# A change to a kernel

A Trainium2 kernel in raw Bass. Each change is traced through the code before it is run; then its result is given, and at the end why.

## The inputs

The reference program's inputs, by name, type and shape:

~~~text
x: float32 [32, 64, 256]
ctx_2048: float32 [32, 64, 256]
mask_BxS2_bf1: bool [32, 64]
L0_attn_wq: float32 [256, 256]
L0_attn_bq: float32 [256]
L0_attn_wk: float32 [256, 256]
L0_attn_bk: float32 [256]
L0_attn_wv: float32 [256, 256]
L0_attn_bv: float32 [256]
L0_attn_wo: float32 [256, 256]
L0_attn_bo: float32 [256]
L0_xattn_Wq: float32 [256, 256]
L0_xattn_Wk: float32 [256, 64]
L0_xattn_Wv: float32 [256, 64]
L0_xattn_Wo: float32 [256, 256]
L0_ffn_gate_w: float32 [8, 256]
L0_ffn_w_gate: float32 [8, 256, 176]
L0_ffn_w_up: float32 [8, 256, 176]
L0_ffn_w_down: float32 [8, 176, 256]
L0_ffn_shgate_w: float32 [256]
L0_ffn_shw_gate: float32 [256, 352]
L0_ffn_shw_up: float32 [256, 352]
L0_ffn_shw_down: float32 [352, 256]
~~~

## The kernel

This version passes the check below. Parts that the changes do not touch are left out, as marked.

~~~python
from contextlib import ExitStack
import numpy as np
import concourse.bass as bass
from concourse import mybir
F32 = mybir.dt.float32
U32 = mybir.dt.uint32
I32 = mybir.dt.int32
U8 = mybir.dt.uint8
BF16 = mybir.dt.bfloat16
F32R = mybir.dt.float32r
ALU = mybir.AluOpType
ACT = mybir.ActivationFunctionType
AX = mybir.AxisListType
P = 128
B, S, D = 32, 64, 256
TILES = B * S // P
# ... lines 17 to 19 left out
SEQS = P // S
HALF = HEADS // 2
NE, H = 8, 176
HC = H // 2
HS = 352
HS_LAST = HS - 2 * P
ROUTE = NE + 2
SLOT_TILES = 2 * TILES + NE
W_ROUTE = 0
W_GU = W_ROUTE + KC * ROUTE
W_DOWN = W_GU + NE * KC * 2 * H
W_SHGATE = W_DOWN + NE * 2 * D
W_SHUP = W_SHGATE + KC * HS
W_SHDOWN = W_SHUP + KC * HS
# ... lines 34 to 41 left out
BIG = float(np.finfo(np.float32).max)
def wait(eng, sem, count):
    if isinstance(count, int) and count <= 0:
        return
    eng.wait_ge(sem, count)
# ... lines 47 to 50 left out
def attention_iterations(eng, body, last):
    for t in range(-1, STEADY.start):
        body(t, t % 2)
    with eng.Fori(0, len(STEADY) // 2) as pair:
        t = STEADY.start + 2 * pair
# ... lines 56 to 59 left out
def spread(ap, axis, n):
    shape = list(ap.shape)
    shape[axis] = n
    return ap.broadcast_to(shape)
def build(nc, a, out):
    with ExitStack() as ctx:
        def sb(name, shape, dt=F32):
            return ctx.enter_context(nc.sbuf_tensor(name, shape, dt))
        def sem(name):
            return ctx.enter_context(nc.semaphore(name))
        ident = sb("ident", [P, P])
# ... lines 71 to 76 stand in the diff
        ones8 = sb("ones8", [P, NE])
# ... lines 78 to 84 stand in the diff
        st3 = sb("st3", [P, 6])
        mv3 = sb("mv3", [P, 2])
        neg_mean3 = sb("neg_mean3", [P, 1])
# ... lines 88 to 94 stand in the diff
        nmx = sb("nmx", [P, TILES])
        lgs = sb("lgs", [P, TILES, NE])
        pe8 = sb("pe8", [P, TILES, NE])
# ... lines 98 to 106 left out
        w_choice = sb("w_choice", [P, 2, TILES])
# ... lines 108 to 114 left out
        pos = sb("pos", [P, 2, TILES], U32)
        pos_now = sb("pos_now", [P, 2, 2], U32)
# ... lines 117 to 121 left out
        ge = sb("ge", [1, SLOT_TILES, NE])
        slot_e = sb("slot_e", [1, SLOT_TILES])
        slot_ei = sb("slot_ei", [1, SLOT_TILES], I32)
        sgt = sb("sgt", [P, TILES])
        sg4 = sb("sg4", [P, TILES])
        with ExitStack() as attention:
# ... lines 128 to 144 left out
            mask_u8 = sb_attn("mask_u8", [P, TILES, S], U8)
# ... lines 146 to 157 left out
            kv_bd = sb_attn("kv_bd", [P, SEQS, 2, P + HALF])
# ... lines 159 to 170 left out
            v_bd = sb_attn("v_bd", [P, 2, SEQS * GROUPS, 2, DH + 1])
# ... lines 172 to 175 left out
            alibi = sb_attn("alibi", [P, HEADS * S])
            key_off = sb_attn("key_off", [P, TILES, S])
            bias_t = sb_attn("bias_t", [P, HEADS * S])
            sc = sb_attn("sc", [P, HEADS * S])
            pr = sb_attn("pr", [P, HEADS * S])
            prT = sb_attn("prT", [P, 8, P])
            w_stage = sb_attn("w_stage", [P, 2, W_PART])
        s_th = sb("s_th", [P, HS])
        s_gg = sb("s_gg", [P, HS])
# ... lines 185 to 202 stand in the diff
        EX, EG, EH, ED = 0, 2, 4, 6
        names = """x_first x_rest w_self w_cross const_in ctx_in w_ffn consts_v consts_p
# ... lines 205 to 211 left out
            ln3_st ln3_mv neg_mean_ready ln3_ve ln3_rs ln3_nb ln3_done xT_mm xh_ready xl_ready route_mm logits_ready
            routing lgs_ready pe8_ready sgt_ready sg4_ready hotb_ready rank_mm pos_ready pos_now_ready slots_ready sent0 sent1
            s_x_ready s_xT_mm s_xh_ready s_xl_ready s_gate_mm s_up_mm
# ... lines 215 to 221 stand in the diff
        ctx_d = a["ctx"].rearrange("b s d -> (b s) d")
# ... lines 223 to 229 stand in the diff
        @block.sync
        def _(sp):
            sp.dma_start(x_all[:, 0:2, :], x_d[:, 0:2, :]).then_inc(sm["x_first"], 16)
            sp.dma_start(ident[:, :], a["ident"]).then_inc(sm["const_in"], 16)
# ... lines 234 to 236 left out
            sp.dma_start(bq1[:, :], a["bq"]).then_inc(sm["w_self"], 16)
            sp.dma_start(block_mask[:, :], a["block_mask"]).then_inc(sm["const_in"], 16)
# ... lines 239 to 244 stand in the diff
            sp.dma_start(before[:, :], a["before"]).then_inc(sm["const_in"], 16)
            sp.dma_start(wo[:, :, :], a["wo"]).then_inc(sm["w_self"], 16)
# ... lines 247 to 252 left out
            sp.dma_start(alibi[:, :], a["alibi"]).then_inc(sm["const_in"], 16)
            for s in range(SEQS):
                src = bass.AP(a["mask"].tensor, a["mask"].offset + s * S, [[0, S], [SEQS * S, TILES], [1, S]])
                sp.dma_start(mask_u8[s * S:(s + 1) * S, :, :], src).then_inc(sm["const_in"], 16)
            sp.dma_start(x_all[:, 2:TILES, :], x_d[:, 2:TILES, :]).then_inc(sm["x_rest"], 16)
            sp.wait_ge(sm["zeros_ready"], 1)
            sp.dma_start(xs_d.rearrange("(n p) d -> p n d", p=P),
                         spread(zeros[:, :].rearrange("p (o d) -> p o d", o=1), 1, SLOT_TILES)).then_inc(sm["zeroed"], 16)
            def next_ctx(t):
                sp.wait_ge(sm["xcT_mm"], t)
                sp.dma_start(ctx_sb[:, :], ctx_d[bass.ds(t * P, P), :]).then_inc(sm["ctx_in"], 16)
            def next_weights(c, half):
                wait(sp, sm["w_lo_ready"], c - 1)
                sp.dma_start(w_stage[:, half, :], a["w_ffn"][:, bass.ds(c * W_PART, W_PART)]).then_inc(sm[f"w_part{half}"], 16)
# ... lines 267 to 270 left out
            with sp.Fori(0, W_PARTS // 2 - 1) as pair:
                c = 2 + 2 * pair
# ... lines 273 to 275 left out
                next_weights(c + 1, 1)
            for t in range(W_PARTS + 1, TILES):
# ... lines 278 to 311 stand in the diff
            nc.gpsimd.memset(eps[:, :], LN_EPS).then_inc(sm["consts_p"], 1)
            pool.wait_ge(sm["consts_p"], 2)
# ... lines 314 to 324 left out
            def rstd3(t):
                wait(pool, sm["ln3_rs"], t)
                rstd(mv3[:, 1:2], ve3[:, :], rs3[:, bass.ds(t, 1)], sm["ln3_mv"], sm["ln3_ve"], sm["ln3_rs"], t + 1)
                pool.wait_ge(sm["neg_mean_ready"], t + 1)
                pool.wait_ge(sm["ln3_rs"], t + 1)
                nc.gpsimd.tensor_tensor(nb3[:, bass.ds(t, 1)], neg_mean3[:, :], rs3[:, bass.ds(t, 1)], ALU.mult).then_inc(sm["ln3_nb"], 1)
            def add_bo(t):
                pool.wait_ge(sm["ln1_done"], t + 1)
                xt = x_all[:, bass.ds(t, 1), :].rearrange("p t d -> p (t d)")
                nc.gpsimd.tensor_tensor(xt, xt, bo[:, :], ALU.add).then_inc(sm["xbo_ready"], 1)
            def score_bias(t):
                wait(pool, sm["sc_ready"], t)
                ko = spread(key_off[:, bass.ds(t, 1), :], 1, HEADS)
# ... lines 338 to 340 left out
            def subtract_max(t):
                pool.wait_ge(sm["smax_ready"], t + 1)
                v = sc[:, :].rearrange("p (h k) -> p h k", h=HEADS)
                nc.gpsimd.tensor_tensor(v, v, spread(smax[:, :].rearrange("p (h o) -> p h o", o=1), 2, S),
                                        ALU.subtract).then_inc(sm["sub_ready"], 1)
            def split_low(c, half):
                pool.wait_ge(sm["w_hi_ready"], c + 1)
                cols = bass.ds(c * W_PART, W_PART)
# ... lines 349 to 365 left out
            nc.gpsimd.memset(zeros[:, :], 0.0).then_inc(sm["zeros_ready"], 1)
            rstd1(0)
            pool.wait_ge(sm["w_self"], 16 * W_SELF)
# ... lines 369 to 371 left out
            pool.wait_ge(sm["pos_ready"], 1)
            def send(t, p):
# ... lines 374 to 410 stand in the diff
            def transpose_x(t):
                pe.wait_ge(sm["ln1_done"], t + 1)
                for k in range(KC):
                    mm = T.transpose(ps[:, A0, k * P:(k + 1) * P], xn1[:, k * P:(k + 1) * P], ident[:, :])
                mm.then_inc(sm["xn1T_mm"], 1)
            def project_kv(t):
                pe.wait_ge(sm["xn1T_ready"], t + 1)
                for k in range(KC):
                    mm = T.matmul(ps[:, A2, :], xn1T[:, k, :], wkv[:, k, :], start=(k == 0), stop=(k == KC - 1))
                mm.then_inc(sm["kv_mm"], 1)
            def project_q(t):
                for c in range(KC):
                    for k in range(KC):
                        mm = T.matmul(ps[:, A0, (KC + c) * P:(KC + c + 1) * P], wq[:, k, c * P:(c + 1) * P], xn1T[:, k, :],
                                      start=(k == 0), stop=(k == KC - 1))
                mm.then_inc(sm["q_mm"], 1)
            def key_value(t):
# ... lines 428 to 430 left out
                alone(pe, sm["pe_passed"])
                for s in range(SEQS):
                    rows = slice(s * S, (s + 1) * S)
                    for c in range(2):
                        for j in range(4):
                            g = c * 4 + j
                            mm = T.matmul(ps[32 * j:32 * j + 32, (A2, A1)[s], c * 33:c * 33 + 33],
                                          kf[rows, g * 32:g * 32 + 32], vo[rows, g, :], start=True, stop=True)
                mm.then_inc(sm["kvs_mm"], 1)
            def query_kv(t):
                pe.wait_ge(sm["kvs_ready"], t + 1)
                pe.wait_ge(sm["qf_ready"], t + 1)
                for c in range(2):
                    for s in range(SEQS):
                        mm = T.matmul(ps[s * S:(s + 1) * S, A1, c * (P + HALF):(c + 1) * (P + HALF)],
                                      qf[:, c, s * S:(s + 1) * S], kv_bd[:, s, c, :], start=True, stop=True)
                mm.then_inc(sm["numden_mm"], 1)
            def transpose_o(t):
                pe.wait_ge(sm["o_ready"], t + 1)
                for k in range(KC):
                    mm = T.transpose(ps[:, A1, k * P:(k + 1) * P], o[:, k * P:(k + 1) * P], ident[:, :])
                mm.then_inc(sm["oT_mm"], 1)
            def project_attn(t):
                pe.wait_ge(sm["oT_ready"], t + 1)
                for k in range(KC):
                    mm = T.matmul(ps[:, A1, 0:D], oT[:, k, :], wo[:, k, :], start=(k == 0), stop=(k == KC - 1))
                mm.then_inc(sm["attn_mm"], 1)
            def transpose_xc(t):
                pe.wait_ge(sm["ctx_in"], 16 * (t + 1))
                pe.wait_ge(sm["q1_ready"], 2 * (t + 2 if has(t, 1) else t + 1))
                for k in range(KC):
                    T.transpose(ps[:, A0, (KC + k) * P:(KC + k + 1) * P], ctx_sb[:, k * P:(k + 1) * P], ident[:, :])
                pe.wait_ge(sm["ln2_done"], t + 1)
                for k in range(KC):
                    mm = T.transpose(ps[:, A0, k * P:(k + 1) * P], xn2[:, k * P:(k + 1) * P], ident[:, :])
# ... lines 466 to 481 left out
            def project_q2(t):
                wait(pe, sm["xl_ready"], t - 2)
                for c in range(KC):
                    for k in range(KC):
                        mm = T.matmul(ps[:, B3, c * P:(c + 1) * P], xwq[:, k, c * P:(c + 1) * P], xcT[:, k, :],
                                      start=(k == 0), stop=(k == KC - 1))
                mm.then_inc(sm["q2_mm"], 1)
            def scores(t, c):
                if c == 0:
# ... lines 491 to 495 left out
                    alone(pe, sm["pe_passed"])
                for j in range(4):
                    q = slice(32 * j, 32 * j + 32)
                    for s in range(SEQS):
                        mm = T.matmul(ps[s * S:(s + 1) * S, B0 + j, c * P:(c + 1) * P],
                                      q2T[q, c, s * S:(s + 1) * S], k_bd[q, c, :, s * S:(s + 1) * S],
# ... lines 502 to 504 left out
            def transpose_probs(t):
                pe.wait_ge(sm["exp_ready"], t + 1)
                for b in range(8):
                    mm = T.transpose(ps[:, B0 + b // 4, (b % 4) * P:(b % 4 + 1) * P], pr[:, b * P:(b + 1) * P],
                                     ident[:, :])
                mm.then_inc(sm["prT_mm"], 1)
            def probs_values(t, q):
                pe.wait_ge(sm["prT_ready"], 2 * (t + 1))
                wait(pe, sm["x2_ready"], t)
                alone(pe, sm["pe_passed"])
                for c in range(2):
                    for j in range(4):
                        for s in range(SEQS):
                            col = (c * 4 + j) * 2 * (DH + 1)
                            mm = T.matmul(ps[s * S:(s + 1) * S, A3, col:col + 2 * (DH + 1)],
                                          prT[:, 2 * j + c, s * S:(s + 1) * S],
# ... lines 521 to 523 left out
            def transpose_o2(t):
                pe.wait_ge(sm["o2_ready"], t + 1)
                for k in range(KC):
                    mm = T.transpose(ps[:, A3, k * P:(k + 1) * P], o2[:, k * P:(k + 1) * P], ident[:, :])
                mm.then_inc(sm["o2T_mm"], 1)
            def project_cross(t):
                pe.wait_ge(sm["o2T_ready"], t + 1)
                for k in range(KC):
                    mm = T.matmul(ps[:, A3, 0:D], o2T[:, k, :], xwo[:, k, :], start=(k == 0), stop=(k == KC - 1))
                mm.then_inc(sm["xo_mm"], 1)
            def product(out_ap, hi, lo, rows, cols, first, last):
                for lhs, rhs, st, en in ((hi, w_hi, first, False), (hi, w_lo, False, False), (lo, w_hi, False, last)):
                    mm = T.matmul(out_ap, lhs, rhs[rows, cols], start=st, stop=en)
                return mm
            def transpose_x3(t):
# ... lines 539 to 545 stand in the diff
                pe.wait_ge(sm["vbd_ready"], min(t + 4, TILES) if isinstance(t, int) else t + 4)
                for k in range(KC):
                    mm = product(ps[:, B2, 0:ROUTE], xh[:, 0, k, :], xl[:, 0, k, :], slice(0, P),
# ... lines 549 to 587 left out
            pe.wait_ge(sm["const_in"], 16 * W_CONST)
            pe.wait_ge(sm["w_self"], 16 * W_SELF)
            pe.wait_ge(sm["w_cross"], 16 * W_CROSS)
# ... lines 591 to 595 left out
            def ranks():
                pe.wait_ge(sm["hotb_ready"], 1)
                for r in range(2):
                    T.matmul(ps[:, LG, 0:NE * TILES], before_b[:, :], hot_b[:, r, :], start=(r == 0), stop=(r == 1))
                for r in range(2):
                    mm = T.matmul(ps[:, LG, NE * TILES:2 * NE * TILES], ones_b[:, :], hot_b[:, r, :], start=(r == 0), stop=(r == 1))
                mm.then_inc(sm["rank_mm"], 1)
            def transpose_sx(t, p):
# ... lines 604 to 610 stand in the diff
                wait(pe, sm["s_h_ready"], t - 1)
                for bank, base, done in ((GT, W_SHGATE, "s_gate_mm"), (UP, W_SHUP, "s_up_mm")):
                    for k in range(KC):
# ... lines 614 to 616 left out
            def transpose_sh(t, p):
                pe.wait_ge(sm["s_h_ready"], t + 1)
                wait(pe, sm["s_hl_ready"], t)
                T.transpose(ps[:, HT, 0:P], s_h[:, p, 0:P], ident[:, :])
                T.transpose(ps[:, HT, P:2 * P], s_h[:, p, P:2 * P], ident[:, :])
                T.transpose(ps[0:HS_LAST, HT, 2 * P:3 * P], s_h[:, p, 2 * P:HS], ident[:, :]).then_inc(sm["hT_mm"], 1)
# ... lines 623 to 630 left out
            def shared(t, p, prev, prev2, nxt):
# ... lines 632 to 634 left out
                if prev:
# ... lines 636 to 642 left out
            with pe.Fori(1, TILES // 2 - 1) as pair:
                t = 2 * pair
# ... lines 645 to 653 left out
            def transpose_slots(i, q):
                p = q % 2
                pe.wait_ge(sm[f"xs_in{q}"], 4 * (i - q) + 16)
                wait(pe, sm["e_xl_ready"], i - 1)
                for k in range(KC):
                    mm = T.transpose(ps[:, EX + p, k * P:(k + 1) * P], xs[:, q, k * P:(k + 1) * P], ident[:, :])
                mm.then_inc(sm["e_xT_mm"], 1)
            def gate_up(i, p, e):
                pe.wait_ge(sm["e_xl_ready"], i + 1)
                wait(pe, sm["e_h_ready"], i - 1)
                for k in range(KC):
                    mm = product(ps[:, EG + p, 0:2 * H], xh[:, p, k, :], xl[:, p, k, :], slice(0, P),
                                 bass.ds(e * (KC * 2 * H) + (W_GU + k * 2 * H), 2 * H), k == 0, k == KC - 1)
# ... lines 667 to 673 left out
            def expert_down(i, p, e):
                pe.wait_ge(sm["e_hl_ready"], i + 1)
                wait(pe, sm["e_y_ready"], i - 1)
# ... lines 677 to 679 left out
                mm.then_inc(sm["e_down_mm"], 1)
# ... lines 681 to 685 left out
            for i in range(SLOT_TILES + 2):
                p = i % 2
                if i < SLOT_TILES:
                    expert[i] = expert_of(i)
                    gate_up(i, p, expert[i])
                if 1 <= i <= SLOT_TILES:
                    transpose_h(i - 1, 1 - p)
                if i + 2 < SLOT_TILES:
# ... lines 694 to 697 left out
        def _(act):
            A = nc.scalar
            def k_exp(t):
                act.wait_ge(sm["k1_ready"], t + 1)
                wait(act, sm["kf_ready"], t)
                A.activation(ke[:, :], k1[:, :], ACT.Exp, bias=minus_one[:, :]).then_inc(sm["ke_ready"], 1)
            def q_exp(t):
                act.wait_ge(sm["q_mm"], t + 1)
                wait(act, sm["qf_ready"], t)
                for c in range(KC):
                    A.activation(q1[:, c, :], ps[:, A0, (KC + c) * P:(KC + c + 1) * P], ACT.Identity,
                                 bias=bq1[:, c:c + 1]).then_inc(sm["q1_ready"], 1)
                act.wait_ge(sm["q1_ready"], 2 * (t + 1))
                A.activation(qe[:, :, :], q1[:, :, :], ACT.Exp, bias=minus_one[:, :]).then_inc(sm["qe_ready"], 1)
            def copy_xcT(t):
                act.wait_ge(sm["xcT_mm"], t + 1)
                wait(act, sm["q2_mm"], t)
                A.activation(xcT[:, :, :].rearrange("p c t -> p (c t)"), ps[:, A0, :], ACT.Copy).then_inc(sm["xcT_ready"], 1)
            def copy_prT(t):
                act.wait_ge(sm["prT_mm"], t + 1)
                wait(act, sm["pv_mm"], t)
                for b in range(2):
                    A.activation(prT[:, 4 * b:4 * b + 4, :].rearrange("p c t -> p (c t)"), ps[:, B0 + b, :],
                                 ACT.Copy).then_inc(sm["prT_ready"], 1)
            def scale_q2(t):
                act.wait_ge(sm["q2_mm"], t + 1)
                wait(act, sm["scores_mm"], t)
                A.activation(q2T[:, :, :].rearrange("p c t -> p (c t)"), ps[:, B3, 0:D], ACT.Copy,
                             scale=DH ** -0.5).then_inc(sm["q2T_ready"], 1)
            def copy_oT(t):
                act.wait_ge(sm["oT_mm"], t + 1)
                wait(act, sm["attn_mm"], t)
                A.activation(oT[:, :, :].rearrange("p c t -> p (c t)"), ps[:, A1, 0:D], ACT.Copy).then_inc(sm["oT_ready"], 1)
            def copy_o2T(t):
                act.wait_ge(sm["o2T_mm"], t + 1)
                wait(act, sm["xo_mm"], t)
                A.activation(o2T[:, :, :].rearrange("p c t -> p (c t)"), ps[:, A3, 0:D], ACT.Copy).then_inc(sm["o2T_ready"], 1)
            def copy_xn1T(t):
                act.wait_ge(sm["xn1T_mm"], t + 1)
                wait(act, sm["q_mm"], t)
                A.activation(xn1T[:, :, :].rearrange("p c t -> p (c t)"), ps[:, A0, 0:D], ACT.Copy).then_inc(sm["xn1T_ready"], 1)
            def score_exp(t):
                act.wait_ge(sm["sub_ready"], t + 1)
                wait(act, sm["prT_mm"], t)
                A.activation(pr[:, :], sc[:, :], ACT.Exp).then_inc(sm["exp_ready"], 1)
# ... lines 743 to 750 stand in the diff
                wait(act, sm["route_mm"], t)
                A.activation(xh[:, 0, :, :].rearrange("p c t -> p (c t)"), ps[:, B3, 0:D], ACT.Copy).then_inc(sm["xh_ready"], 1)
# ... lines 753 to 759 stand in the diff
                if has(t, 1):
                    copy_xn1T(t + 1)
# ... lines 762 to 781 left out
            act.wait_ge(sm["consts_v"], 4)
            attention_iterations(act, body, TILES + 4)
# ... lines 784 to 790 stand in the diff
                A.activation(xh[:, p, :, :].rearrange("p c t -> p (c t)"), ps[:, TX, 0:D], ACT.Copy).then_inc(sm["s_xh_ready"], 1)
            def shared_tanh(t, p):
                act.wait_ge(sm["s_gate_mm"], t + 1)
                wait(act, sm["s_gg_ready"], t)
                A.activation(s_th[:, :], ps[:, GT + p, 0:HS], ACT.Tanh, scale=0.5).then_inc(sm["s_th_ready"], 1)
            def sh_high(t, p):
                act.wait_ge(sm["hT_mm"], t + 1)
                wait(act, sm["s_down_mm"], t - 1)
                A.activation(s_hh[:, p, 0:2, :].rearrange("p c t -> p (c t)"), ps[:, HT, 0:2 * P], ACT.Copy)
                A.activation(s_hh[0:HS_LAST, p, 2, :], ps[0:HS_LAST, HT, 2 * P:3 * P], ACT.Copy).then_inc(sm["s_hh_ready"], 1)
            def shared(t, p, prev, nxt, nxt2):
# ... lines 802 to 804 left out
                if prev:
                    sh_high(t - 1, 1 - p)
                if nxt2:
# ... lines 808 to 814 left out
            A.activation(sgt[:, :], lg[:, :, NE:NE + 1].rearrange("p t o -> p (t o)"), ACT.Tanh, scale=0.5).then_inc(sm["sgt_ready"], 1)
            act.wait_ge(sm["lgs_ready"], 1)
            A.activation(pe8[:, :, :], lgs[:, :, :], ACT.Exp).then_inc(sm["pe8_ready"], 1)
            shared(0, 0, False, True, True)
            shared(1, 1, True, True, True)
            with act.Fori(1, TILES // 2 - 1) as pair:
                t = 2 * pair
# ... lines 822 to 826 left out
            def slots_high(i, p):
                act.wait_ge(sm["e_xT_mm"], i + 1)
                A.activation(xh[:, p, :, :].rearrange("p c t -> p (c t)"), ps[:, EX + p, 0:D], ACT.Copy).then_inc(sm["e_xh_ready"], 1)
            def expert_tanh(i, p):
                act.wait_ge(sm["gu_mm"], i + 1)
                wait(act, sm["e_gg_ready"], i - 1)
                A.activation(e_th[:, p, :], ps[:, EG + p, 0:H], ACT.Tanh, scale=0.5).then_inc(sm["e_th_ready"], 1)
            def h_high(i, p):
                act.wait_ge(sm["e_hT_mm"], i + 1)
                wait(act, sm["e_down_mm"], i - 1)
                A.activation(e_hh[:, p, :, :].rearrange("p c t -> p (c t)"), ps[0:HC, EH + p, 0:2 * P], ACT.Copy).then_inc(sm["e_hh_ready"], 1)
            def copy_y(i, q):
                act.wait_ge(sm["e_down_mm"], i + 1)
                wait(act, sm[f"ys_out{q}"], 4 * (i - q))
                A.activation(e_y[:, q, :], ps[:, ED + q % 2, 0:D], ACT.Copy).then_inc(sm["e_y_ready"], 1)
            def experts(i, q, prev, prev2, nxt2):
                p = q % 2
                expert_tanh(i, p)
                if prev:
                    h_high(i - 1, 1 - p)
                if nxt2:
                    slots_high(i + 2, p)
                if prev2:
                    copy_y(i - 2, (q + 2) % 4)
            slots_high(0, 0)
            slots_high(1, 1)
            for i in range(8):
                experts(i, i % 4, i >= 1, i >= 2, True)
            with act.Fori(2, SLOT_TILES // 4 - 1) as quad:
                i = 4 * quad
                for q in range(4):
                    experts(i + q, q, True, True, True)
            for q in range(4):
                experts(SLOT_TILES - 4 + q, q, True, True, q < 2)
# ... lines 861 to 866 stand in the diff
            def xt(t):
                return x_all[:, bass.ds(t, 1), :].rearrange("p t d -> p (t d)")
            V.memset(minus_one[:, :], -1.0).then_inc(sm["consts_v"], 1)
            V.memset(vo[:, :, 32:33], 1.0).then_inc(sm["consts_v"], 1)
            def ln1_stats(t):
                wait(v, sm["ln1_rs"], t)
                wait(v, sm["ln1_done"], t)
                alone(v, sm["dve_passed"])
                V.bn_stats(st1[:, :], xt(t)).then_inc(sm["ln1_st"], 1)
                v.wait_ge(sm["ln1_st"], t + 1)
                alone(v, sm["dve_passed"])
                V.bn_aggr(mv1[:, :], st1[:, :]).then_inc(sm["ln1_mv"], 1)
            def ln1_norm(t):
                v.wait_ge(sm["ln1_rs"], t + 1)
                wait(v, sm["xn1T_mm"], t)
                V.tensor_scalar(xn1[:, :], xt(t), mv1[:, 0:1], rs1[:, :], ALU.subtract, ALU.mult).then_inc(sm["ln1_done"], 1)
# ... lines 883 to 900 left out
            def block_diagonal(t):
                v.wait_ge(sm["kvs_mm"], t + 1)
                wait(v, sm["numden_mm"], t)
                for s in range(SEQS):
# ... lines 905 to 924 left out
            def residual1(t):
                v.wait_ge(sm["attn_mm"], t + 1)
                v.wait_ge(sm["xbo_ready"], t + 1)
                V.tensor_tensor(xt(t), ps[:, A1, 0:D], xt(t), ALU.add).then_inc(sm["x1_ready"], 1)
            def ln2_stats(t):
# ... lines 930 to 933 left out
                V.bn_stats(st2[:, :], xt(t)).then_inc(sm["ln2_st"], 1)
# ... lines 935 to 937 left out
            def ln2_norm(t):
                v.wait_ge(sm["ln2_rs"], t + 1)
                wait(v, sm["xcT_mm"], t)
                V.tensor_scalar(xn2[:, :], xt(t), mv2[:, 0:1], rs2[:, :], ALU.subtract, ALU.mult).then_inc(sm["ln2_done"], 1)
# ... lines 942 to 974 left out
            def residual2(t):
                v.wait_ge(sm["xo_mm"], t + 1)
                V.tensor_tensor(xt(t), ps[:, A3, 0:D], xt(t), ALU.add).then_inc(sm["x2_ready"], 1)
            def ln3_stats(t):
                v.wait_ge(sm["x2_ready"], t + 1)
                alone(v, sm["dve_passed"])
                V.bn_stats(st3[:, :], xt(t)).then_inc(sm["ln3_st"], 1)
# ... lines 982 to 1039 left out
            v.wait_ge(sm["w_self"], 16 * W_SELF)
            V.tensor_scalar(bkv[:, 0:D], bkv[:, 0:D], 1.0, None, ALU.add).then_inc(sm["consts_v"], 1)
            V.tensor_scalar(bq1[:, :], bq1[:, :], 1.0, None, ALU.add).then_inc(sm["consts_v"], 1)
            v.wait_ge(sm["const_in"], 16 * W_CONST)
            v.wait_ge(sm["w_cross"], 16 * W_CROSS)
# ... lines 1045 to 1114 left out
            V.tensor_copy(pos[:, :, :], posf[:, :, :]).then_inc(sm["pos_ready"], 1)
# ... lines 1116 to 1121 left out
            def shared_h(t, p):
# ... lines 1123 to 1128 left out
                V.scalar_tensor_tensor(out=s_h[:, p, :], in0=s_gg[:, :], scalar=sg4[:, bass.ds(t, 1)], in1=ps[:, UP + p, 0:HS],
# ... lines 1130 to 1136 left out
            def residual3(t):
                v.wait_ge(sm["s_down_mm"], t + 1)
                V.tensor_tensor(xt(t), ps[:, DN, 0:D], xt(t), ALU.add).then_inc(sm["x3_ready"], 1)
            def shared(t, p, prev, prev2, nxt):
# ... lines 1141 to 1143 left out
                if prev:
# ... lines 1145 to 1151 left out
            with v.Fori(1, TILES // 2 - 1) as pair:
                t = 2 * pair
# ... lines 1154 to 1170 left out
                V.scalar_tensor_tensor(out=e_h[:, p, :], in0=e_gg[:, p, :], scalar=0.5, in1=ps[:, EG + p, H:2 * H],
                                       op0=ALU.mult, op1=ALU.mult).then_inc(sm["e_h_ready"], 1)
            def h_low(i, p):
                v.wait_ge(sm["e_hh_ready"], i + 1)
                V.tensor_tensor(e_hl[:, p, :, :].rearrange("p c t -> p (c t)"), ps[0:HC, EH + p, 0:2 * P],
                                e_hh[:, p, :, :].rearrange("p c t -> p (c t)").bitcast(F32), ALU.subtract).then_inc(sm["e_hl_ready"], 1)
            def experts(i, p, prev, nxt2):
                expert_h(i, p)
                if prev:
                    h_low(i - 1, 1 - p)
                if nxt2:
                    slots_low(i + 2, p)
            slots_low(0, 0)
            slots_low(1, 1)
            experts(0, 0, False, True)
            experts(1, 1, True, True)
            with v.Fori(1, SLOT_TILES // 2 - 1) as pair:
                i = 2 * pair
                experts(i, 0, True, True)
                experts(i + 1, 1, True, True)
# ... lines 1191 to 1224 stand in the diff
    from concourse.bass_utils import run_bass_kernel_spmd as _run
    i = {k: np.asarray(v) for k, v in inputs.items()}
    def chunks(w, c=KC):
        return np.ascontiguousarray(w.reshape(c, w.shape[0] // c, w.shape[1]).transpose(1, 0, 2))
    def experts(w, c):
        return np.ascontiguousarray(w.reshape(NE, c, w.shape[1] // c, w.shape[2]).transpose(2, 0, 1, 3))
    pos = np.arange(P)
    slopes = (2.0 ** (-8.0 / HEADS * np.arange(1, HEADS + 1))).astype(np.float32)
    order = [c * 8 + j * 2 + h for j in range(4) for c in range(2) for h in range(2)]
    rel = (np.arange(S)[None, :] - (pos % S)[:, None]).astype(np.float32)
    alibi = slopes[order][None, :, None] * rel[:, None, :]
    w_ffn = np.zeros((P, W_ALL), np.float32)
    w_ffn[:, W_GU:W_DOWN] = experts(np.concatenate([i["L0_ffn_w_gate"], i["L0_ffn_w_up"]], 2), KC).reshape(P, -1)
    w_ffn[:HC, W_DOWN:W_SHGATE] = experts(i["L0_ffn_w_down"], 2).reshape(HC, -1)
    pad = np.zeros((D, 1), np.float32)
    w_ffn[:, W_ROUTE:W_GU] = chunks(np.concatenate(
        [i["L0_ffn_gate_w"].T, i["L0_ffn_shgate_w"][:, None], pad], 1)).reshape(P, -1)
# ... lines 1242 to 1245 left out
    arrays = {
        "x": i["x"], "ctx": i["ctx_2048"], "mask": i["mask_BxS2_bf1"].view(np.uint8),
        "ident": np.eye(P, dtype=np.float32),
        "own_head": (pos[:, None] // DH == np.arange(HALF)[None, :]).astype(np.float32),
        "block_mask": (pos[:, None] // DH == pos[None, :] // DH).astype(np.float32),
# ... lines 1251 to 1256 stand in the diff
        "before": (pos[:, None] < pos[None, :]).astype(np.float32),
        "wq": chunks(i["L0_attn_wq"].T), "wkv": chunks(np.concatenate([i["L0_attn_wk"].T, i["L0_attn_wv"].T], 1)),
        "wo": chunks(i["L0_attn_wo"].T),
        "bq": np.ascontiguousarray(i["L0_attn_bq"].reshape(KC, P).T),
        "bkv": np.concatenate([i["L0_attn_bk"], i["L0_attn_bv"]]), "bo": i["L0_attn_bo"],
# ... lines 1262 to 1267 left out
    for name, arr in arrays.items():
        feeds[f"in_{name}_dram"] = arr
        args[name] = nc.dram_tensor(f"in_{name}_dram", arr.shape, _mybir.dt.from_np(arr.dtype), kind="ExternalInput").ap()
    out = nc.dram_tensor("out_0_dram", (B, S, D), F32, kind="ExternalOutput").ap()
# ... lines 1272 to 1274 left out
~~~

## The check

Each version is built for the chip and then run in the instruction-level simulator with its race detector on. The run must end, and the outputs must be finite and agree with the reference within bounds. A version can fail by a data race, a semaphore race, a deadlock, NaN or inf, wrong values, a read of memory that it has not written, or a refusal by the build. The simulator fills memory that was never written with NaN and refuses most reads of bytes that still belong to an earlier tile.

## Change 1, to the kernel above

~~~diff
--- before.py
+++ after.py
@@ -71,6 +71,7 @@
         neg_half = sb("neg_half", [P, 1])
         eps = sb("eps", [P, 1])
         minus_one = sb("minus_one", [P, 1])
+        out_rows = sb("out_rows", [P, TILES, 2])
         rev8 = sb("rev8", [P, NE])
         not_first = sb("not_first", [P, NE, TILES])
         iota_slot = sb("iota_slot", [1, SLOT_TILES])
@@ -78,7 +79,7 @@
         before = sb("before", [P, P])
         before_b = sb("before_b", [P, P], BF16)
         ones_b = sb("ones_b", [P, P], BF16)
-        zeros = sb("zeros", [P, D])
+        zeros = sb("zeros", [P, D + 1])
         w_hi = sb("w_hi", [P, W_ALL], F32R)
         w_lo = sb("w_lo", [P, W_ALL], F32R)
         x_all = sb("x_all", [P, TILES, D])
@@ -88,7 +89,7 @@
         ve3 = sb("ve3", [P, 1])
         rs3 = sb("rs3", [P, TILES])
         nb3 = sb("nb3", [P, TILES])
-        xn3 = sb("xn3", [P, 2, D])
+        xn3 = sb("xn3", [P, 2, 2, D + 1])
         xh = sb("xh", [P, 2, KC, P], F32R)
         xl = sb("xl", [P, 2, KC, P], F32R)
         lg = sb("lg", [P, TILES, NE + 1])
@@ -185,18 +186,19 @@
         s_h = sb("s_h", [P, 2, HS])
         s_hh = sb("s_hh", [P, 2, 3, P], F32R)
         s_hl = sb("s_hl", [P, 2, 3, P], F32R)
-        xs = sb("xs", [P, 4, D])
+        xs = sb("xs", [P, 4, D + 1])
+        out_row = sb("out_row", [P, 4], U32)
         e_th = sb("e_th", [P, 2, H])
         e_gg = sb("e_gg", [P, 2, H])
         e_h = sb("e_h", [P, 2, H])
         e_hh = sb("e_hh", [HC, 2, 2, P], F32R)
         e_hl = sb("e_hl", [HC, 2, 2, P], F32R)
         e_y = sb("e_y", [P, 4, D])
-        yg = sb("yg", [P, 2, 2, D])
+        yg = sb("yg", [P, 4, 2, D])
         y1 = sb("y1", [P, 2, D])
-        y2 = sb("y2", [P, 2, D])
-        xs_d = nc.dram_tensor("xs_rows", (SLOT_TILES * P, D), F32).ap()
-        ys_d = nc.dram_tensor("ys_rows", (SLOT_TILES * P, D), F32).ap()
+        y2 = sb("y2", [P, 4, D])
+        xs_d = nc.dram_tensor("xs_rows", (SLOT_TILES * P, D + 1), F32).ap()
+        y_d = nc.dram_tensor("y_rows", (2 * B * S + 1, D), F32).ap()
         ps = ctx.enter_context(nc.psum_tensor("ps", [P, 8, 512], F32))
         A0, A1, A2, A3, B0, B1, B2, B3 = range(8)
         TX, GT, UP, HT, DN, LG = 0, 1, 3, 5, 6, 7
@@ -215,7 +217,8 @@
             s_th_ready s_gg_ready s_h_ready hT_mm s_hh_ready s_hl_ready s_down_mm x3_ready
             xs_in0 xs_in1 xs_in2 xs_in3
             e_xT_mm e_xh_ready e_xl_ready gu_mm e_th_ready e_gg_ready e_h_ready e_hT_mm e_hh_ready e_hl_ready
-            e_down_mm e_y_ready ys_out0 ys_out1 ys_out2 ys_out3 gathered0 gathered1 y1_ready y_ready stored0 stored1
+            e_down_mm e_y_ready ys_out0 ys_out1 ys_out2 ys_out3 out_rows_ready out_row_ready y_in0 y_in1 y_in2 y_in3 y1_ready y_ready
+            stored0 stored1 stored2 stored3
             dve_passed pe_passed pool_passed"""
         sm = {n: sem(n) for n in names.split()}
         x_d = a["x"].rearrange("b s d -> (b s) d").rearrange("(t p) d -> p t d", p=P)
@@ -223,7 +226,7 @@
         out_d = out.rearrange("b s d -> (b s) d")
         def bcast(vec, n):
             return bass.AP(vec.tensor, vec.offset, [[0, P], [1, n]])
-        W_SELF, W_CROSS, W_CONST = 6, 4, 10 + SEQS
+        W_SELF, W_CROSS, W_CONST = 6, 4, 11 + SEQS
         def alone(eng, passed):
             eng.sem_inc(passed, 1)
         block = ctx.enter_context(nc.Block())
@@ -239,6 +242,7 @@
             sp.dma_start(own_head[:, :], a["own_head"]).then_inc(sm["const_in"], 16)
             sp.dma_start(row_head[:, :], a["row_head"]).then_inc(sm["const_in"], 16)
             sp.dma_start(row_half[:, :], a["row_half"]).then_inc(sm["const_in"], 16)
+            sp.dma_start(out_rows[:, :, :], a["out_rows"]).then_inc(sm["const_in"], 16)
             sp.dma_start(rev8[:, :], a["rev8"]).then_inc(sm["const_in"], 16)
             sp.dma_start(not_first[:, :, :].rearrange("p e t -> p (e t)"), a["not_first"]).then_inc(sm["const_in"], 16)
             sp.dma_start(iota_slot[:, :], a["iota_slot"]).then_inc(sm["const_in"], 16)
@@ -278,34 +282,30 @@
                 next_ctx(t)
             def load_slots(i, q):
                 wait(sp, sm["e_xT_mm"], i - 3)
+                wait(sp, sm["out_row_ready"], i - 3)
                 sp.dma_start(xs[:, q, :], xs_d[bass.ds(i * P, P), :]).then_inc(sm[f"xs_in{q}"], 16)
-            def store_slots(i, q):
-                sp.wait_ge(sm["e_y_ready"], i + 1)
-                sp.dma_start(ys_d[bass.ds(i * P, P), :], e_y[:, q, :]).then_inc(sm[f"ys_out{q}"], 16)
             for p in range(2):
                 sp.wait_ge(sm[f"sent{p}"], 16 * TILES)
-            for i in range(6):
-                load_slots(i, i % 4)
-            load_slots(6, 2)
-            store_slots(0, 0)
-            load_slots(7, 3)
-            store_slots(1, 1)
-            with sp.Fori(2, SLOT_TILES // 4) as quad:
+            for i in range(4):
+                load_slots(i, i)
+            with sp.Fori(1, SLOT_TILES // 4) as quad:
                 i = 4 * quad
                 for q in range(4):
                     load_slots(i + q, q)
-                    store_slots(i + q - 6, (q + 2) % 4)
-            for i in range(SLOT_TILES - 6, SLOT_TILES):
-                store_slots(i, i % 4)
-            def store_out(t, p):
-                sp.wait_ge(sm["y_ready"], t + 1)
-                sp.dma_start(out_d[bass.ds(t * P, P), :], y2[:, p, :]).then_inc(sm[f"stored{p}"], 16)
-            with sp.Fori(0, TILES // 2) as pair:
-                t = 2 * pair
-                store_out(t, 0)
-                store_out(t + 1, 1)
-            for p in range(2):
-                sp.wait_ge(sm[f"stored{p}"], 8 * TILES)
+            def load_y(t, q):
+                wait(sp, sm["y_ready"], t - 3)
+                sp.dma_start(yg[:, q, :, :], y_d[bass.ds(t * 2 * P + 1, 2 * P), :].rearrange("(p r) d -> p r d", r=2)
+                             ).then_inc(sm[f"y_in{q}"], 16)
+            for q in range(4):
+                sp.wait_ge(sm[f"ys_out{q}"], 4 * SLOT_TILES)
+            for t in range(4):
+                load_y(t, t)
+            with sp.Fori(1, TILES // 4) as quad:
+                t = 4 * quad
+                for q in range(4):
+                    load_y(t + q, q)
+            for q in range(4):
+                sp.wait_ge(sm[f"stored{q}"], 4 * TILES)
         @block.gpsimd
         def _(pool):
             nc.gpsimd.memset(neg_half[:, :], -0.5).then_inc(sm["consts_p"], 1)
@@ -374,37 +374,48 @@
                 wait(pool, sm[f"sent{p}"], 16 * (t - p))
                 nc.gpsimd.tensor_copy(pos_now[:, p, :], pos[:, :, bass.ds(t, 1)].rearrange("p r t -> p (r t)")
                                       ).then_inc(sm["pos_now_ready"], 1)
+                nc.gpsimd.tensor_copy(xn3[:, p, :, D:D + 1].rearrange("p r o -> p (r o)"),
+                                      out_rows[:, bass.ds(t, 1), :].rearrange("p t r -> p (t r)")
+                                      ).then_inc(sm["out_rows_ready"], 1)
                 pool.wait_ge(sm["pos_now_ready"], t + 1)
+                pool.wait_ge(sm["out_rows_ready"], t + 1)
                 pool.wait_ge(sm["s_x_ready"], t + 1)
                 alone(pool, sm["pool_passed"])
                 for r in range(2):
                     nc.gpsimd.indirect_dma_start(
                         out=xs_d[:, :], out_offset=bass.IndirectOffsetOnAxis(ap=pos_now[:, p, r:r + 1], axis=0),
-                        in_=xn3[:, p, :], in_offset=None).then_inc(sm[f"sent{p}"], 16)
+                        in_=xn3[:, p, r, :], in_offset=None).then_inc(sm[f"sent{p}"], 16)
             send(0, 0)
             send(1, 1)
             with pool.Fori(1, TILES // 2) as pair:
                 t = 2 * pair
                 send(t, 0)
                 send(t + 1, 1)
-            def gather(t, p):
-                pool.wait_ge(sm["pos_now_ready"], TILES + t + 1)
-                wait(pool, sm["y_ready"], t - 1)
+            def rows_out(i, q):
+                pool.wait_ge(sm[f"xs_in{q}"], 4 * (i - q) + 16)
+                wait(pool, sm[f"ys_out{q}"], 4 * (i - q))
+                nc.gpsimd.tensor_copy(out_row[:, q:q + 1], xs[:, q, D:D + 1]).then_inc(sm["out_row_ready"], 1)
+            def scatter_out(i, q):
+                pool.wait_ge(sm["out_row_ready"], i + 1)
+                pool.wait_ge(sm["e_y_ready"], i + 1)
                 alone(pool, sm["pool_passed"])
-                for r in range(2):
-                    nc.gpsimd.indirect_dma_start(
-                        out=yg[:, p, r, :], out_offset=None, in_=ys_d[:, :],
-                        in_offset=bass.IndirectOffsetOnAxis(ap=pos_now[:, p, r:r + 1], axis=0)).then_inc(sm[f"gathered{p}"], 16)
-            for p in range(2):
-                pool.wait_ge(sm[f"sent{p}"], 16 * TILES)
+                nc.gpsimd.indirect_dma_start(
+                    out=y_d[:, :], out_offset=bass.IndirectOffsetOnAxis(ap=out_row[:, q:q + 1], axis=0),
+                    in_=e_y[:, q, :], in_offset=None).then_inc(sm[f"ys_out{q}"], 16)
+            rows_out(0, 0)
+            rows_out(1, 1)
+            for i in range(4):
+                rows_out(i + 2, (i + 2) % 4)
+                scatter_out(i, i)
+            with pool.Fori(1, SLOT_TILES // 4 - 1) as quad:
+                i = 4 * quad
+                for q in range(4):
+                    rows_out(i + q + 2, (q + 2) % 4)
+                    scatter_out(i + q, q)
             for q in range(4):
-                pool.wait_ge(sm[f"ys_out{q}"], 4 * SLOT_TILES)
-            gather(0, 0)
-            gather(1, 1)
-            with pool.Fori(1, TILES // 2) as pair:
-                t = 2 * pair
-                gather(t, 0)
-                gather(t + 1, 1)
+                if q < 2:
+                    rows_out(SLOT_TILES - 2 + q, q + 2)
+                scatter_out(SLOT_TILES - 4 + q, q)
         @block.tensor
         def _(pe):
             T = nc.tensor
@@ -539,7 +550,7 @@
                 pe.wait_ge(sm["ln3_done"], t + 1)
                 pe.wait_ge(sm["sc_ready"], min(t + 3, TILES) if isinstance(t, int) else t + 3)
                 for k in range(KC):
-                    mm = T.transpose(ps[:, B3, k * P:(k + 1) * P], xn3[:, 0, k * P:(k + 1) * P], ident[:, :])
+                    mm = T.transpose(ps[:, B3, k * P:(k + 1) * P], xn3[:, 0, 0, k * P:(k + 1) * P], ident[:, :])
                 mm.then_inc(sm["xT_mm"], 1)
             def router(t):
                 pe.wait_ge(sm["xl_ready"], t + 1)
@@ -604,7 +615,7 @@
                 pe.wait_ge(sm["s_x_ready"], t + 1)
                 wait(pe, sm["s_xl_ready"], t)
                 for k in range(KC):
-                    mm = T.transpose(ps[:, TX, k * P:(k + 1) * P], xn3[:, p, k * P:(k + 1) * P], ident[:, :])
+                    mm = T.transpose(ps[:, TX, k * P:(k + 1) * P], xn3[:, p, 0, k * P:(k + 1) * P], ident[:, :])
                 mm.then_inc(sm["s_xT_mm"], 1)
             def shared_gate_up(t, p):
                 pe.wait_ge(sm["s_xl_ready"], t + 1)
@@ -743,8 +754,8 @@
             def split_high(c, half):
                 act.wait_ge(sm[f"w_part{half}"], 8 * (c - half) + 16)
                 A.activation(w_hi[:, bass.ds(c * W_PART, W_PART)], w_stage[:, half, :], ACT.Copy).then_inc(sm["w_hi_ready"], 1)
-            def normalise3(t, p):
-                return A.activation(xn3[:, p, :], x_all[:, bass.ds(t, 1), :].rearrange("p t d -> p (t d)"), ACT.Identity,
+            def normalise3(t, p, r):
+                return A.activation(xn3[:, p, r, 0:D], x_all[:, bass.ds(t, 1), :].rearrange("p t d -> p (t d)"), ACT.Identity,
                                     bias=nb3[:, bass.ds(t, 1)], scale=rs3[:, bass.ds(t, 1)])
             def x_high(t):
                 act.wait_ge(sm["xT_mm"], t + 1)
@@ -753,7 +764,7 @@
             def ln3_norm(t):
                 act.wait_ge(sm["ln3_nb"], t + 1)
                 wait(act, sm["xT_mm"], t)
-                normalise3(t, 0).then_inc(sm["ln3_done"], 1)
+                normalise3(t, 0, 0).then_inc(sm["ln3_done"], 1)
             def body(t, q):
                 if has(t, -4):
                     x_high(t - 4)
@@ -784,7 +795,8 @@
             def shared_x(t, p):
                 wait(act, sm["s_xT_mm"], t - 1)
                 wait(act, sm[f"sent{p}"], 16 * (t - p))
-                normalise3(t, p).then_inc(sm["s_x_ready"], 1)
+                normalise3(t, p, 0)
+                normalise3(t, p, 1).then_inc(sm["s_x_ready"], 1)
             def shared_x_high(t, p):
                 act.wait_ge(sm["s_xT_mm"], t + 1)
                 wait(act, sm["s_up_mm"], t - 1)
@@ -861,6 +873,13 @@
             h_high(SLOT_TILES - 1, 1)
             copy_y(SLOT_TILES - 2, 2)
             copy_y(SLOT_TILES - 1, 3)
+            def store_out(t, q):
+                act.wait_ge(sm["y_ready"], t + 1)
+                act.dma_start(out_d[bass.ds(t * P, P), :], y2[:, q, :]).then_inc(sm[f"stored{q}"], 16)
+            with act.Fori(0, TILES // 4) as quad:
+                t = 4 * quad
+                for q in range(4):
+                    store_out(t + q, q)
         @block.vector
         def _(v):
             V = nc.vector
@@ -1191,34 +1210,21 @@
             experts(SLOT_TILES - 2, 0, True, False)
             experts(SLOT_TILES - 1, 1, True, False)
             h_low(SLOT_TILES - 1, 1)
-            def gather_rows(t, p):
-                wait(v, sm[f"gathered{p}"], 16 * (t - p))
-                V.tensor_copy(pos_now[:, p, :], pos[:, :, bass.ds(t, 1)].rearrange("p r t -> p (r t)")
-                              ).then_inc(sm["pos_now_ready"], 1)
-            def combine(t, p):
-                v.wait_ge(sm[f"gathered{p}"], 16 * (t - p) + 32)
-                V.scalar_tensor_tensor(out=y1[:, p, :], in0=yg[:, p, 0, :], scalar=w_choice[:, 0, bass.ds(t, 1)], in1=xt(t),
+            def combine(t, q):
+                p = q % 2
+                v.wait_ge(sm[f"y_in{q}"], 4 * (t - q) + 16)
+                V.scalar_tensor_tensor(out=y1[:, p, :], in0=yg[:, q, 0, :], scalar=w_choice[:, 0, bass.ds(t, 1)], in1=xt(t),
                                        op0=ALU.mult, op1=ALU.add).then_inc(sm["y1_ready"], 1)
                 v.wait_ge(sm["y1_ready"], t + 1)
-                wait(v, sm[f"stored{p}"], 8 * (t - p))
-                V.scalar_tensor_tensor(out=y2[:, p, :], in0=yg[:, p, 1, :], scalar=w_choice[:, 1, bass.ds(t, 1)], in1=y1[:, p, :],
+                wait(v, sm[f"stored{q}"], 4 * (t - q))
+                V.scalar_tensor_tensor(out=y2[:, q, :], in0=yg[:, q, 1, :], scalar=w_choice[:, 1, bass.ds(t, 1)], in1=y1[:, p, :],
                                        op0=ALU.mult, op1=ALU.add).then_inc(sm["y_ready"], 1)
-            for p in range(2):
-                v.wait_ge(sm[f"sent{p}"], 16 * TILES)
-            gather_rows(0, 0)
-            gather_rows(1, 1)
-            gather_rows(2, 0)
-            combine(0, 0)
-            gather_rows(3, 1)
-            combine(1, 1)
-            with v.Fori(1, TILES // 2 - 1) as pair:
-                t = 2 * pair
-                gather_rows(t + 2, 0)
-                combine(t, 0)
-                gather_rows(t + 3, 1)
-                combine(t + 1, 1)
-            combine(TILES - 2, 0)
-            combine(TILES - 1, 1)
+            for t in range(4):
+                combine(t, t)
+            with v.Fori(1, TILES // 4) as quad:
+                t = 4 * quad
+                for q in range(4):
+                    combine(t + q, q)
 def kernel(**inputs):
     import concourse.bacc as _bacc
     from concourse import mybir as _mybir
@@ -1251,6 +1257,7 @@
         "row_head": ((pos[:, None] % 32) // DH == np.arange(2)[None, :]).astype(np.float32),
         "row_half": (pos[:, None] // S == np.arange(2)[None, :]).astype(np.float32),
         "alibi": np.ascontiguousarray(alibi.reshape(P, HEADS * S)),
+        "out_rows": (2 * (np.arange(TILES)[None, :, None] * P + pos[:, None, None]) + np.arange(2) + 1).astype(np.float32),
         "rev8": np.tile(NE - np.arange(NE, dtype=np.float32), (P, 1)),
         "not_first": np.tile((np.arange(NE * TILES) % TILES > 0).astype(np.float32), (P, 1)),
         "iota_slot": np.arange(SLOT_TILES, dtype=np.float32)[None],
~~~

### Trace

1. Hunks in order.
- `out_rows` [P,16,2] added; `zeros` gets D+1 columns; `xn3` becomes [P,2,2,257].
- `xs` becomes [P,4,257]; `out_row` [P,4] U32 added; `yg` and `y2` get four slots; `xs_d` gets column 257; `ys_d` becomes `y_d` (4097, 256).
- Semaphores: `gathered0/1` go; `out_rows_ready`, `out_row_ready`, `y_in0..3`, `stored2/3` come.
- `W_CONST` 10+SEQS becomes 11+SEQS, with one more `const_in` load.
- SP: slot loads wait also on `out_row_ready`; slot stores go; `load_y` comes; output stores move to ACT.
- Pool: `send` copies the row numbers; `gather` becomes `rows_out` plus `scatter_out`.
- PE: transposes read `xn3[:, p, 0, ...]`. ACT: `normalise3` runs twice in `shared_x`; `store_out` added.
- Vector: `gather_rows` removed; `combine` over four slots. Host: `out_rows` array.

2. Constants: TILES = 16, SLOT_TILES = 40. The host array broadcasts [1,16,1]·128 + [128,1,1] with [2], giving [128,16,2], value 2(128t+p)+r+1, from 1 to 4096. These are exact in fp32. The destination has the same shape. One added load and one added count in `W_CONST` agree.

3. Does Pool read `out_rows` before it lands? Pool passes `pool.wait_ge(sm["pos_ready"], 1)`. Vector raises `pos_ready` after `v.wait_ge(sm["const_in"], 16 * W_CONST)`. That chain covers the new load, and `out_rows` lies outside the attention stack.

4. Widened rows. `zeros` is memset whole, so every row of `xs_d` gets 257 zeros. The fill's view "p (o d)" with o=1 gives d=257, matching `xs_d`. A padding slot therefore carries row number 0. The wait of Pool on `zeroed` before sends is in lines left out and untouched by the diff.

5. `send(t, p)`. Pool writes column D of `xn3[:, p, 0..1]`. The DMAs that last read this slot were those of t-2: each tile adds 32 to `sent{p}`, so after tile t-2 the count is 16·(t-p): t=2 gives 32, t=14 gives 224. The line `wait(pool, sm[f"sent{p}"], 16 * (t - p))` precedes both copies. ACT writes only 0:D, disjoint bytes. The DMA waits `out_rows_ready` t+1 and `s_x_ready` t+1. The first `normalise3` has no increment. The second has it, on ACT, whose queue is strict FIFO, and increments fire on instruction completion. PE's read of `xn3[:, p, 0, ...]` rests on the same count. The merged view "p r o -> p (r o)" has o=1, so it is a plain stride of 257 for two elements, all in the free dimension.

6. Attention-phase use of `xn3`: `ln3_norm` writes `[0, 0, 0:D]` and `transpose_x3` reads the same index. All printed readers have been renamed.

7. `load_slots(i, q)`. Slot q last held tile i-4, read by the PE transpose and by Pool's row copy. `e_xT_mm` ≥ i-3 and `out_row_ready` ≥ i-3 cover both. Loads: 0..3, then quads 1..9 give 4..39. `xs_in{q}` at tile i is 4(i-q)+16: i=4 gives 32, i=39 gives 160, matching PE's waits.

8. Pool's rows. First block: rows 0,1, then rows 2..5 with scatters 0..3. Fori(1,9): i=4..32, rows to 37, scatters to 35. Tail: rows 38 (q=2), 39 (q=3), scatters 36..39. Nothing is skipped. `rows_out(4,0)` waits `ys_out0` ≥ 16, from scatter 0, already issued two turns before. In the loop with q=2 it is `rows_out(i+4, 0)`, waiting 4(i+4), the count after scatter i, issued earlier in that trip. Overwriting `out_row[:, q]` is thus guarded, and the scatter waits `out_row_ready` i+1. The copy casts fp32 to U32 SBUF to SBUF, as is done for `pos`.

9. `e_y`. ACT's `copy_y` waits `ys_out{q}` 4(i-q), now raised by 16 from the scatter; the scatter waits `e_y_ready` i+1. The removed store carried exactly these two relations.

10. A cycle? Load i needs the row copy i-4, which Pool issues after scatter i-7, which needs `copy_y(i-7)`. ACT issues that in `experts(i-5)` after `slots_high(i-3)`, which needs load i-3, an earlier one. `copy_y(i-7)` in turn needs scatter i-11. For i=8: copy 4 follows scatter 1, needing `copy_y(1)` in `experts(3)`, needing load 5. Each edge points to a smaller load, so no cycle.

11. Row 0 of `y_d`. All 5120-4096 = 1024 padding slots write it, within one scatter and across scatters on different `ys_out{q}` with none waiting for the other. Is that a write-write conflict? For a repeated index the Trainium skill's DMA page says each duplicate's write goes out separately and one lands. No read takes row 0: `load_y` starts at t·256+1. So values are safe. A detector resolving actual rows across DMAs might still object. The two DMAs of `send` already write `xs_d[:, :]` without mutual order and are accepted, but their rows differ, so that does not settle it. How the detector treats indirect destinations is not printed. This stays an open risk.

12. Coverage of `y_d`. Each token and choice holds one slot and its own number, so rows 1..4096 are all written. SP waits all four `ys_out{q}` ≥ 160 = 10·16 before any load. `load_y(15)` ends at 3841+256 = 4097 exclusive, in bounds. Row t·256+1+2p+r lands in `yg[p, q, r]`, equal to the host formula.

13. `load_y` slot reuse: `y_ready` ≥ t-3 means combine t-4 finished. Tile 4 waits 1. `y_in{q}` is 4(t-q)+16: tile 15 gives 64. `y2[q]` is rewritten after `stored{q}` ≥ 4(t-q): tile 4 waits 16. SP's last waits are 64 = 4 stores of 16.

14. `y1` has two slots, and the old `gathered` chain implied `y_ready` ≥ t-1. Now `y_in` only implies t-3. Does combine t overwrite `y1[p]` while t-2's second operation reads it? In between, `combine(t-1)` issued its first operation and Vector waited `y1_ready` ≥ t on it. That operation stands behind the read in Vector's FIFO, so its completion puts the read in the past. Read-after-write inside combine has its own `y1_ready` wait.

15. `pos_now` no longer has a Vector writer; `pos_now_ready` serves only `send`, up to 16. ACT's stores come after the expert work and wait `y_ready`, which does not depend on them except through `stored{q}` of four tiles earlier. ACT is an HWDGE issuer of plain copies.

16. Space: growth is 128+4+2064+16+16+4096+2048 = 8372 bytes a partition. The total cannot be formed from the printed lines. The large visible items are `w_hi` and `w_lo`, near 48 KB each, and `x_all`, 16 KB, against about 208 KiB usable. The `s_*` buffers still precede `xs`, so the early reuse of attention bytes keeps its layout, and `xs`, `yg`, `out_row` are written only after all sends. Six more semaphores net.

17. Weighing: every slot, count and loop edge closes. The riskiest new access is the unordered repeated write of `y_d` row 0, harmless in value because `y_d[bass.ds(t * 2 * P + 1, 2 * P), :]` never reads it. A race report there is possible, not shown. The version is expected to pass.

Verdict before the run: it passes the check (chance of passing: 80 in 100).

### Result

The version failed with a data race.

~~~text
RaceCondition: Single-core race (core 0)
WRITE(y_rows) without proper synchronization with prior op WRITE(y_rows) that updates ys_out2 to 144, but this WRITE only waited on ys_out2 >= 128. Both are SDMA packets (numbered per (queue, engine) ring, over the whole run, in the order their producers registered them): prior is packets on SWDGE queue 0 (qPoolDynamic) engines 9,10,11,12,13,14,15 (#66 on engine 0); current is packets on SWDGE queue 0 (qPoolDynamic) engines 0,1,2,3,4,5,6,7,8,9,10,11,12,13,14,15 (#67 on engine 0): the two DMAs spray these bytes over their engines differently (or the simulator does not know which engine moves wh [cut]
Prior Instruction I-788 :  PL DMACopy out=[dt.float32@y_rows_set:[[256, 4097], [1, 256]]] in=[dt.float32@e_y_set+512:[[1024, 128], [1, 256]], dt.uint32@out_row_set+2:[[4, 128], [1, 1]], R[Pool_last_index_786]] queue=qPoolDynamic mode=Copy oob_is_err=True cce_op=AluOpType.bypass single_packet=False ant_dge_precooked=False  update:S[ys_out2]+=16
Current Instruction I-797 :  PL DMACopy out=[dt.float32@y_rows_set:[[256, 4097], [1, 256]]] in=[dt.float32@e_y_set+768:[[1024, 128], [1, 256]], dt.uint32@out_row_set+3:[[4, 128], [1, 1]], R[Pool_last_index_795]] queue=qPoolDynamic mode=Copy oob_is_err=True cce_op=AluOpType.bypass single_packet=False ant_dge_precooked=False  update:S[ys_out3]+=16
~~~

## Trying a fix

Step 11 found this: scatter 34 raises `ys_out2` to 144, and scatter 35 rewrites padding row 0 of `y_rows` knowing only 128. `scatter_out` must wait for scatter i-1: `4 * i` on `ys_out3` for q=0, else `4 * (i - q) + 16`. `rows_out` already covers i-2. The message is cut.

~~~diff
--- before.py
+++ after.py
@@ -399,4 +399,5 @@
                 pool.wait_ge(sm["out_row_ready"], i + 1)
                 pool.wait_ge(sm["e_y_ready"], i + 1)
+                wait(pool, sm[f"ys_out{(q + 3) % 4}"], 4 * i if q == 0 else 4 * (i - q) + 16)
                 alone(pool, sm["pool_passed"])
                 nc.gpsimd.indirect_dma_start(
~~~

Scatter 35 now waits `ys_out2` >= 144, and scatter 4 waits `ys_out3` >= 16; each awaited scatter is already issued, so no cycle arises. The next increment of the awaited semaphore comes from a later Pool scatter, so the wait is safe. Repeated row 0 inside one scatter remains, but scatter 34 drew no report of its own. `load_y`, `combine` and the stores have not yet been shown to run clean, which is the main risk. Chance of passing: 86 in 100.

The patched version passed the check.

The passing run confirms that ordering each scatter behind the previous one clears the report and leaves loads, combines and stores sound; it was not run on a chip. The patch cures the fault but gives up the overlap of all neighbouring scatters, also where their rows differ. "must wait" is too strong: private rows for unused slots would also do. "already covers i-2" fails for scatters 38 and 39 ("if q < 2"); the new chain orders them.

## Why change 1 failed

The message gives the deciding rule: of two DMA writes to the same DRAM bytes, the second must be ordered behind the first's completion, here by a wait on the first's semaphore. Before the change, `store_slots` wrote `ys_d[bass.ds(i * P, P), :]`, so every slot tile had rows of its own, padding included, and no order was needed. Whatever a chip would leave in row 0, `load_y` starts at `t * 2 * P + 1`, so no output reads it.

The trace in hindsight. Step 11 found the place and even asked the right question, but closed it as an "open risk", and step 17 called it "harmless in value". That weighed the value read later, while the check fails a run on unordered writes to the same memory. The printed code gave the ground for expecting a report: 1024 slots with number 0, one row as their target, and `rows_out` waits that never cover the previous scatter. The Trainium skill's DMA page also says that nothing orders DMAs across the 16 engines.

Step 11 also said of the scatters "none waiting for the other". That is too broad: in the loop `rows_out(i + q + 2, ...)` waits on the scatter two tiles back, so only neighbours are free there. In the tail that call stops after q = 1, so scatters 38 and 39 have less order still. Following those waits would have shown that a tile with unused slots can collide with the next tile when that one has unused slots too. One wait on the previous scatter, as in the patched version, closes both places.

The counts in steps 7, 8, 12 and 13 hold, and the passing run agrees with them and with step 14's `y1` argument.

To carry over. When a scatter sends unused slots to one dummy row, check whether two scatters that no wait orders can both hit it; that nobody reads the row protects the values, not the race check.
